# A change to a kernel

A Trainium2 kernel in raw Bass. Each change is traced through the code before it is run; then its result is given, and at the end why.

## The inputs

From the reference program:

~~~python
kernel_name = 'mk_decoder_postln_d1_seqx_r4_000eb5'
~~~

The reference program's inputs, by name, type and shape:

~~~text
x: float32 [1, 2048, 256]
ctx_1024: float32 [1, 1601, 256]
L0_attn_Wq: float32 [256, 512]
L0_attn_Wk: float32 [256, 512]
L0_attn_Wv: float32 [256, 512]
L0_attn_Wo: float32 [512, 256]
L0_attn_bo: float32 [256]
L0_xattn_Wq: float32 [256, 256]
L0_xattn_bq: float32 [256]
L0_xattn_Wk: float32 [256, 256]
L0_xattn_bk: float32 [256]
L0_xattn_Wv: float32 [256, 256]
L0_xattn_bv: float32 [256]
L0_xattn_Wo: float32 [256, 256]
L0_xattn_bo: float32 [256]
L0_ffn_gate_w: float32 [16, 256]
L0_ffn_w1: float32 [16, 128, 256]
L0_ffn_w3: float32 [16, 128, 256]
L0_ffn_w2: float32 [16, 256, 128]
L0_ffn_sw1: float32 [128, 256]
L0_ffn_sw3: float32 [128, 256]
L0_ffn_sw2: float32 [256, 128]
~~~

## The kernel

This version passes the check below. Parts that the changes do not touch are left out, as marked.

~~~python
from contextlib import ExitStack
import concourse.bass as bass
from concourse import mybir
F32 = mybir.dt.float32
BF16 = mybir.dt.bfloat16
F32R = mybir.dt.float32r
ALU = mybir.AluOpType
ACT = mybir.ActivationFunctionType
X = mybir.AxisListType.X
P = 128
SEQ, DIM = 2048, 256
KEYS = 1601
TILES = SEQ // P
CHUNK = 512
CHUNKS = SEQ // CHUNK
TPC = CHUNK // P
DK = DIM // P
S_HEADS, S_DH = 8, 64
S_HID = S_HEADS * S_DH
SF = S_HID // P
S_SCALE = S_DH ** -0.5
C_HEADS, C_DH = 16, 16
C_SCALE = C_DH ** -0.5
GROUP = 4
GROUPS = C_HEADS // GROUP
KT = -(-KEYS // P)
LASTK = KEYS - (KT - 1) * P
VW = P // GROUP
SPLIT = 6
LEVELS = 3
SROWS = SPLIT * C_DH
Q_LEVEL = (0, 0, 0, 1, 1, 2)
K_LEVEL = (0, 1, 2, 0, 1, 0)
PIECES = 4
PW = -(-KEYS // PIECES)
UNITS = TPC * GROUP * PIECES
SPLIT_STEPS = 6
LEAD = KT + 4
EXPERTS, HID, TOPK = 16, 128, 4
FFN = EXPERTS + 1
EW = 2 * DK * HID + DIM
W_SLOTS = 4
AHEAD = 3
GATE_FIRST = (CHUNKS - 1) * TPC
EPS = 1e-5
R3 = -(-(5 * 1024 + DK * KEYS + 3 * DK * DIM) // 8) * 8
def krows(kt):
    return P if kt < KT - 1 else LASTK
def buffer(G):
    return (G + 1) % GROUPS
def piece(n):
    at = 0 if n == 0 else PW + (n - 1) * (PW - 1)
    return at, PW if n == 0 else PW - 1
assert sum(piece(n)[1] for n in range(PIECES)) == KEYS and LASTK > 0
def decoder_layer(nc, a, out):
    with ExitStack() as ctx:
        def sb(name, shape, dt=F32):
            return ctx.enter_context(nc.sbuf_tensor(name, shape, dt))
        def sem(name):
            return ctx.enter_context(nc.semaphore(name))
        kparts_d = nc.dram_tensor("kparts_d", (LEVELS, DIM, KEYS), BF16).ap()
        qparts_d = nc.dram_tensor("qparts_d", (LEVELS, DIM, SEQ), BF16).ap()
        psum = ctx.enter_context(nc.psum_tensor("psum", [P, 8 * CHUNK], F32))
        def bank(n, w=1):
            return psum[:, n * CHUNK:(n + w) * CHUNK]
        MAX_BANKS = (3, 6, 7)
        ST_BANKS = 3
        x_sb = sb("x_sb", [P, TILES, DIM])
        numT = sb("numT", [P, CHUNK])
        attn = sb("attn", [P, TPC, GROUPS, GROUP, C_DH])
        attnT = sb("attnT", [P, DK, CHUNK])
        wo_c = sb("wo_c", [P, DK, DIM])
        den_rec = sb("den_rec", [P, TPC, GROUP, 1])
        ident = sb("ident", [P, P])
        ident_b = sb("ident_b", [P, P], BF16)
        half_neg = sb("half_neg", [P, TPC])
        stats = sb("stats", [P, TPC, 6])
        meanvar = sb("meanvar", [P, TPC, 2])
        var_eps = sb("var_eps", [P, TPC])
        rstd = sb("rstd", [P, TPC])
        bq_c = sb("bq_c", [P, DK])
        bk_c = sb("bk_c", [P, DK])
        small = sb("small", [P, 64])
        mpart = sb("mpart", [P, 2, TPC * GROUP, PIECES])
        negmax = sb("negmax", [P, TPC * GROUP])
        nres = sb("nres", [P, TPC * GROUP])
        mlev = sb("mlev", [P, TPC, LEVELS, GROUP], BF16)
        maxT = sb("maxT", [LEVELS * GROUP, 2, CHUNK], BF16)
        bo_row = sb("bo_row", [P, DIM])
        bv_row = sb("bv_row", [P, DIM])
        boc_row = sb("boc_row", [P, DIM])
        nkmax = sb("nkmax", [P, SF])
        ksum = sb("ksum", [P, SF])
        krec = sb("krec", [P, SF])
        gate_wT = sb("gate_wT", [P, DK, EXPERTS])
        logits, probs, zero_gate, gate_work, gate_equal, gate_count = (
            sb(name, [P, TILES, EXPERTS]) for name in
            ("logits", "probs", "zero_gate", "gate_work", "gate_equal", "gate_count"))
        top8 = sb("top8", [P, TILES, 8])
        gate_parts = sb("gate_parts", [P, TILES, 2, EXPERTS], F32R)
        sel_f = sb("sel_f", [P, EXPERTS])
        expert_sel = sb("expert_sel", [P, EXPERTS], F32R)
        tanh_h = sb("tanh_h", [P, 2, CHUNK])
        weighted = sb("weighted", [P, CHUNK])
        ffnT = attnT
        in_attention = ExitStack()
        def early(name, shape):
            return in_attention.enter_context(nc.sbuf_tensor(name, shape, F32))
        xT = early("xT", [P, DK, SEQ])
        region3 = early("region3", [P, R3])
        region1 = early("region1", [P, C_HEADS * (KEYS + 1) // 2 + KT * C_HEADS * VW])
        ekT = region1[:, 0:SF * SEQ].rearrange("p (f n) -> p f n", f=SF)
        v_s = region1[:, SF * SEQ:2 * SF * SEQ].rearrange("p (t n) -> p t n", t=TILES)
        KW = C_HEADS * KEYS // 2
        kstack = region1[:, 0:KW].bitcast(BF16).rearrange("p (h n) -> p h n", h=C_HEADS)
        vals = region1[:, KW:KW + KT * C_HEADS * VW].rearrange("p (t h w) -> p t h w", t=KT, h=C_HEADS)
        region2 = early("region2", [P, 4 * CHUNK // 2 * GROUP + 3 * GROUP * CHUNK])
        def r2(at, n):
            return region2[:, at:at + n]
        ek = r2(0, TILES * CHUNK).rearrange("p (t n) -> p t n", t=TILES)
        context = r2(TILES * CHUNK, SF * P).rearrange("p (f n) -> p f n", f=SF)
        kf = r2(0, DK * KEYS).rearrange("p (f n) -> p f n", f=DK)
        kres = r2(DK * KEYS, KEYS)
        kpart = r2(3 * KEYS + 1, 3 * KEYS + 3).bitcast(BF16)[:, 0:DK * LEVELS * KEYS].rearrange(
            "p (k f n) -> p k f n", k=LEVELS, f=DK)
        qexp = r2(0, 2 * S_HID).rearrange("p (b n) -> p b n", b=2)
        qnorm = r2(1024, 2 * S_HID).rearrange("p (b n) -> p b n", b=2)
        qsT = r2(2048, 2 * S_HID).rearrange("p (b n) -> p b n", b=2)
        resid = r2(3072, 2 * DIM).rearrange("p (b n) -> p b n", b=2)
        qf = r2(3584, DK * CHUNK)
        qres = r2(4608, DK * CHUNK)
        qpart = r2(5632, LEVELS * DK * CHUNK // 2).bitcast(BF16).rearrange("p (k n) -> p k n", k=LEVELS)
        qstack = r2(3 * GROUP * CHUNK, 4 * GROUP * CHUNK // 2).bitcast(BF16).rearrange("p (b h n) -> p b h n", b=4, h=GROUP)
        prob = r2(0, 3 * GROUP * CHUNK).rearrange("p (b h n) -> p b h n", b=3, h=GROUP)
        def r3(at, n, **k):
            return region3[:, at:at + n]
        wq_s, wk_s, wv_s = (r3(1024 * n, 1024).rearrange("p (k n) -> p k n", k=DK) for n in range(3))
        wo_s = r3(3072, 1024).rearrange("p (f n) -> p f n", f=SF)
        fold = r3(4096, 1024).rearrange("p (f n) -> p f n", f=SF)
        ctxT = r3(5120, DK * KEYS).rearrange("p (k n) -> p k n", k=DK)
        wq_c, wk_c, wv_c = (r3(5120 + DK * KEYS + 512 * n, 512).rearrange("p (k n) -> p k n", k=DK)
                            for n in range(3))
        in_attention.close()
        x2_hi = sb("x2_hi", [P, DK, SEQ], F32R)
        x2_lo = sb("x2_lo", [P, DK, SEQ], F32R)
        comb = sb("comb", [P, SEQ], F32R)
        w_raw = sb("w_raw", [P, W_SLOTS, EW])
        blend_s = sb("blend_s", [P, CHUNK])
        sb("rest_of_region3", [P, R3 - DK * SEQ - SEQ - W_SLOTS * EW - CHUNK])
        w_hi = sb("w_hi", [P, FFN, EW], F32R)
        w_lo = sb("w_lo", [P, FFN, EW], F32R)
        act_hi = sb("act_hi", [P, 2, CHUNK], F32R)
        act_lo = sb("act_lo", [P, 2, CHUNK], F32R)
        act_h = sb("act_h", [P, 2, CHUNK])
        silu_h = sb("silu_h", [P, CHUNK])
        def sems(*names):
            return [sem(n) for n in names]
        ld_xT, ld_wk, ld_wv, ld_wq, ld_wo, ld_x, ld_ctx, ld_cw, ld_bias, ld_woc = sems(
            "ld_xT", "ld_wk", "ld_wv", "ld_wq", "ld_wo", "ld_x", "ld_ctx", "ld_cw", "ld_bias", "ld_woc")
        (consts_ready, zeros_ready, x_biased, kT_ready, kmax_ready, k_exp, v_ready, v_copied, ekT_ready,
         ek_copied, ctx_ready, ctx_copied, fold_ready, fold_copied) = sems(
            "consts_ready", "zeros_ready", "x_biased", "kT_ready", "kmax_ready", "k_exp", "v_ready",
            "v_copied", "ekT_ready", "ek_copied", "ctx_ready", "ctx_copied", "fold_ready", "fold_copied")
        kc_ready, kc_copied, k_split, k_written, k_stacked, vc_ready, vc_copied = sems(
            "kc_ready", "kc_copied", "k_split", "k_written", "k_stacked", "vc_ready", "vc_copied")
        (q_ready, q_centred, q_exp, qn_ready, qT_ready, qT_copied, y_ready, y_read, b_var, b_rstd,
         x1_ready, x1T_ready, x1T_copied, qp_ready, qf_copied, q_split, q_written) = sems(
            "q_ready", "q_centred", "q_exp", "qn_ready", "qT_ready", "qT_copied", "y_ready", "y_read",
            "b_var", "b_rstd", "x1_ready", "x1T_ready", "x1T_copied", "qp_ready", "qf_copied", "q_split",
            "q_written")
        q_stacked = sems(*(f"q_stacked{g}" for g in range(GROUPS)))
        (max_scores, max_read, max_split, maxT_ready, maxT_copied, max_stacked, st_ready, p_ready,
         pv_done, num_copied, den_ready, attn_ready, co_ready, co_read, c_var, c_rstd, x2_ready, x2T_ready,
         x2T_copied) = sems(
            "max_scores", "max_read", "max_split", "maxT_ready", "maxT_copied", "max_stacked",
            "st_ready", "p_ready", "pv_done", "num_copied", "den_ready", "attn_ready", "co_ready", "co_read",
            "c_var", "c_rstd", "x2_ready", "x2T_ready", "x2T_copied")
        gate_centred, gate_exp, zero_ready = sems("gate_centred", "gate_exp", "zero_ready")
        ld_w = sems(*(f"ld_w{n}" for n in range(W_SLOTS)))
        w_hi_ready, w_lo_ready, x2_hi_ready, x2_lo_ready, logits_copied, comb_copied, gate_turned, gate_ready = sems(
            "w_hi_ready", "w_lo_ready", "x2_hi_ready", "x2_lo_ready", "logits_copied", "comb_copied",
            "gate_turned", "gate_ready")
        blend_ready, blend_copied, weighted_ready, act_ready, act_hi_ready, act_lo_ready = sems(
            "blend_ready", "blend_copied", "weighted_ready", "act_ready", "act_hi_ready", "act_lo_ready")
        sel_ready, x1_biased, attnT_ready, attnT_copied = sems("sel_ready", "x1_biased", "attnT_ready", "attnT_copied")
        (logits_ready, h_ready, tanh_ready, h_read,
         act_done, ffn_copied, ffnN_ready, ffnN_read, d_var, d_rstd, out_ready, out_written) = sems(
            "logits_ready", "h_ready", "tanh_ready",
            "h_read", "act_done", "ffn_copied", "ffnN_ready", "ffnN_read",
            "d_var", "d_rstd", "out_ready", "out_written")
        vec_step = sem("vec_step")
        pool_step = sem("pool_step")
        block = ctx.enter_context(nc.Block())
        def units_until(step):
            return min(CHUNKS * GROUPS * UNITS, -(-UNITS * (step + 1 + LEAD) // KT))
        STEPS = CHUNKS * GROUPS * KT
        @block.sync
        def _(sp):
            sp.dma_start(xT[:, :, :], a["xT"].rearrange("(k p) n -> p k n", p=P)).then_inc(ld_xT, 16)
            sp.dma_start(wv_s, a["L0_attn_Wv"].rearrange("(k p) n -> p k n", p=P)).then_inc(ld_wv, 16)
            sp.dma_start(ctxT, a["ctxT"].rearrange("(k p) n -> p k n", p=P)).then_inc(ld_ctx, 16)
            sp.dma_start(wq_s, a["L0_attn_Wq"].rearrange("(k p) n -> p k n", p=P)).then_inc(ld_wq, 16)
            for w, name in ((wq_c, "L0_xattn_Wq"), (wk_c, "L0_xattn_Wk"), (wv_c, "L0_xattn_Wv")):
                sp.dma_start(w, a[name].rearrange("(k p) n -> p k n", p=P)).then_inc(ld_cw, 16)
            sp.dma_start(wo_c[:, :, :], a["L0_xattn_Wo"].rearrange("(k p) n -> p k n", p=P)).then_inc(ld_woc, 16)
            sp.wait_ge(k_split, 1)
            for k in range(LEVELS):
                sp.dma_start(kparts_d[k].rearrange("(f p) n -> p f n", p=P), kpart[:, k]).then_inc(k_written, 16)
            sp.wait_ge(k_written, 16 * LEVELS)
            for b in range(SPLIT):
                sp.dma_start(kstack[C_DH * b:C_DH * b + C_DH, :, :],
                             kparts_d[K_LEVEL[b]].rearrange("(h d) n -> d h n", d=C_DH)).then_inc(k_stacked, 16)
            def load_weights(e):
                slot = e % W_SLOTS
                if e >= W_SLOTS:
                    sp.wait_ge(w_lo_ready, e - W_SLOTS + 1)
                for n, name in enumerate(("w1T", "w3T")):
                    src = a[name][:, e, :] if e < EXPERTS else a["s" + name]
                    sp.dma_start(w_raw[:, slot, n * DK * HID:(n + 1) * DK * HID].rearrange("p (k n) -> p k n", k=DK),
                                 src.rearrange("(k p) n -> p k n", p=P)).then_inc(ld_w[slot], 16)
                sp.dma_start(w_raw[:, slot, 2 * DK * HID:EW],
                             a["w2T"][:, e, :] if e < EXPERTS else a["sw2T"]).then_inc(ld_w[slot], 16)
            def stack_queries(G):
                c, g = divmod(G, GROUPS)
                if G == GROUPS - 1:
                    sp.wait_ge(q_written, 16 * CHUNKS)
                if G >= 4:
                    sp.wait_ge(st_ready, GROUP * KT * (G - 3))
                for b in range(SPLIT):
                    sp.dma_start(
                        qstack[C_DH * b:C_DH * b + C_DH, buffer(G), :, :],
                        qparts_d[Q_LEVEL[b], g * GROUP * C_DH:(g + 1) * GROUP * C_DH,
                                 c * CHUNK:(c + 1) * CHUNK].rearrange("(h d) n -> d h n", d=C_DH)
                    ).then_inc(q_stacked[g], 16)
            def stack_max(G):
                sp.wait_ge(maxT_copied, G + 1)
                for k in range(LEVELS):
                    sp.dma_start(qstack[SROWS + k:SROWS + k + 1, buffer(G), :, :],
                                 maxT[GROUP * k:GROUP * k + GROUP, G % 2, :]).then_inc(max_stacked, 16)
# ... lines 240 to 248 left out
            for G in range(n + 2):
# ... lines 250 to 253 left out
                if G == 2:
                    sp.wait_ge(vc_ready, KT)
                    for e in range(W_SLOTS):
                        load_weights(e)
# ... lines 258 to 266 left out
            def link(ins):
                n[0] += 1
                ins.then_inc(pool_step, 1)
                pool.wait_ge(pool_step, n[0])
# ... lines 271 to 292 left out
            def inverse_deviation(var, done, t, w):
                pool.wait_ge(var, t + 1)
                at = t % TPC if w == 1 else 0
                pool.tensor_tensor(rstd[:, at:at + w], var_eps[:, at:at + w], half_neg[:, 0:w],
                                   ALU.pow).then_inc(done, 1)
            def second_part_x2(c, k):
                pool.wait_ge(x2_hi_ready, DK * c + k + 1)
                part = (slice(None), k, slice(c * CHUNK, (c + 1) * CHUNK))
                pool.tensor_tensor(x2_lo[part], attnT[:, k, :], x2_hi[part].bitcast(F32),
                                   ALU.subtract).then_inc(x2_lo_ready, 1)
            def second_part_w(e):
                pool.wait_ge(w_hi_ready, e + 1)
                pool.tensor_tensor(w_lo[:, e, :], w_raw[:, e % W_SLOTS, :], w_hi[:, e, :].bitcast(F32),
                                   ALU.subtract).then_inc(w_lo_ready, 1)
# ... lines 307 to 324 left out
        def _(act):
# ... lines 326 to 371 left out
            def copy_max(G):
                act.wait_ge(maxT_ready, G + 1)
                if G >= 2:
                    act.wait_ge(max_stacked, 16 * LEVELS * (G - 1))
                act.activation(maxT[:, G % 2, :], bank(5).bitcast(BF16)[0:LEVELS * GROUP, 0:CHUNK],
                               ACT.Copy).then_inc(maxT_copied, 1)
            def copy_num(G):
                act.wait_ge(pv_done, KT * (G + 1))
                if G >= 1:
                    act.wait_ge(den_ready, G)
                act.activation(numT[:, :], bank(4), ACT.Copy).then_inc(num_copied, 1)
            def copy_attnT(c, k):
                act.wait_ge(attnT_ready, DK * c + k + 1)
                if c >= 1:
                    act.wait_ge(logits_ready, c)
                    act.wait_ge(x2_lo_ready, DK * c)
                act.activation(attnT[:, k, :], bank(5), ACT.Copy).then_inc(attnT_copied, 1)
            def copy_x2T(c, k):
                act.wait_ge(x2T_ready, DK * c + k + 1)
                if k == 0:
                    act.wait_ge(co_ready, 2 * (c + 1))
                act.activation(attnT[:, k, :], bank(5), ACT.Copy).then_inc(x2T_copied, 1)
                act.wait_ge(x2T_copied, DK * c + k + 1)
                act.activation(x2_hi[:, k, c * CHUNK:(c + 1) * CHUNK], attnT[:, k, :], ACT.Copy).then_inc(x2_hi_ready, 1)
            def copy_logits(c):
                act.wait_ge(logits_ready, c + 1)
                act.activation(logits[:, TPC * c:TPC * (c + 1), :].rearrange("p t e -> p (t e)"),
                               bank(5)[:, 0:TPC * EXPERTS], ACT.Copy).then_inc(logits_copied, 1)
            def exp_gate(call, lo, hi):
                act.wait_ge(gate_centred, call)
                act.activation(gate_work[:, lo:hi, :], gate_work[:, lo:hi, :], ACT.Exp).then_inc(gate_exp, 1)
            def first_part_w(e):
                act.wait_ge(ld_w[e % W_SLOTS], 16 * 3 * (e // W_SLOTS + 1))
                act.activation(w_hi[:, e, :], w_raw[:, e % W_SLOTS, :], ACT.Copy).then_inc(w_hi_ready, 1)
            copy_max(0)
            act.wait_ge(q_written, 16 * CHUNKS)
            for G in range(CHUNKS * GROUPS):
                c, g = divmod(G, GROUPS)
                for kt in range(KT):
                    s = KT * G + kt
                    r = krows(kt)
                    if s >= 3:
# ... lines 414 to 439 left out
            def copy_ffn(c):
                act.wait_ge(act_done, FFN * (c + 1))
                if c == 0:
                    act.wait_ge(logits_ready, CHUNKS)
                    act.wait_ge(x2_lo_ready, DK * CHUNKS)
                else:
                    act.wait_ge(ffnN_ready, 2 * c)
                for d in range(DK):
                    act.activation(ffnT[:, d, :], bank(6 + d), ACT.Copy).then_inc(ffn_copied, 1)
# ... lines 449 to 482 left out
        def _(pe):
# ... lines 484 to 502 left out
                                       start=(k == 0), stop=(k == DK - 1))
                    mm.then_inc(v_ready, 1)
                if t >= 1:
                    u = t - 1
                    pe.wait_ge(k_exp, 4)
                    if u >= 2:
                        pe.wait_ge(ek_copied, u - 1)
                    for f in range(SF):
                        mm = pe.transpose(bank(4 + u % 2)[:, f * P:(f + 1) * P], ekT[:, f, u * P:(u + 1) * P],
                                          ident[:, :])
                    mm.then_inc(ekT_ready, 1)
            pe.wait_ge(v_copied, TILES)
            pe.wait_ge(ek_copied, TILES)
            for f in range(SF):
                for t in range(TILES):
                    mm = pe.matmul(bank(6)[:, f * P:(f + 1) * P], v_s[:, t, f * P:(f + 1) * P],
                                   ek[:, t, f * P:(f + 1) * P], start=(t == 0), stop=(t == TILES - 1))
            mm.then_inc(ctx_ready, 1)
            pe.wait_ge(ld_ctx, 16)
            pe.wait_ge(ld_cw, 16 * 3)
            for f in range(DK):
                if f == 1:
                    pe.wait_ge(fold_copied, 1)
                for n in range(0, KEYS, CHUNK):
                    w = min(CHUNK, KEYS - n)
                    for k in range(DK):
                        mm = pe.matmul(bank(4 * f + n // CHUNK)[:, 0:w], wk_c[:, k, f * P:(f + 1) * P],
                                       ctxT[:, k, n:n + w], start=(k == 0), stop=(k == DK - 1))
                mm.then_inc(kc_ready, 1)
                if f == 0:
                    pe.wait_ge(ctx_copied, 2)
                    pe.wait_ge(ld_wo, 16)
                    for j in range(SF):
                        mm = pe.matmul(bank(4 + j // 2)[:, (j % 2) * DIM:(j % 2 + 1) * DIM], context[:, j, :],
                                       wo_s[:, j, :], start=True, stop=True)
                    mm.then_inc(fold_ready, 1)
            pe.wait_ge(ld_wq, 16)
            pe.wait_ge(kc_copied, 2)
            for i in range(TILES + 13):
                if i < TILES:
                    if i >= 2:
                        pe.wait_ge(q_centred, i - 1)
                    for k in range(DK):
                        mm = pe.matmul(bank(i % 2), xT[:, k, i * P:(i + 1) * P], wq_s[:, k, :],
                                       start=(k == 0), stop=(k == DK - 1))
                    mm.then_inc(q_ready, 1)
                t = i - 2
                if 0 <= t < TILES:
                    pe.wait_ge(qn_ready, t + 1)
                    if t >= 2:
                        pe.wait_ge(qT_copied, t - 1)
                    for f in range(SF):
                        mm = pe.transpose(bank(2 + t % 2)[:, f * P:(f + 1) * P],
                                          qnorm[:, t % 2, f * P:(f + 1) * P], ident[:, :])
                    mm.then_inc(qT_ready, 1)
                t = i - 3
                if 0 <= t < TILES:
                    pe.wait_ge(qT_copied, t + 1)
                    if t >= 1:
                        pe.wait_ge(y_read, t)
                    for f in range(SF):
                        mm = pe.matmul(bank(4)[:, 0:DIM], qsT[:, t % 2, f * P:(f + 1) * P], fold[:, f, :],
                                       start=(f == 0), stop=(f == SF - 1))
                    mm.then_inc(y_ready, 1)
                t = i - 6
                if 0 <= t < TILES:
                    pe.wait_ge(x1_ready, t + 1)
                    if t >= 1:
                        pe.wait_ge(x1T_copied, t)
                    for k in range(DK):
                        mm = pe.transpose(bank(5)[:, k * P:(k + 1) * P], x_sb[:, t, k * P:(k + 1) * P], ident[:, :])
                    mm.then_inc(x1T_ready, 1)
                if (i - 10) % TPC == 0 and 0 <= (i - 10) // TPC < CHUNKS:
                    c = (i - 10) // TPC
                    pe.wait_ge(x1T_copied, TPC * (c + 1))
                    if c >= 1:
                        pe.wait_ge(qf_copied, DK * c)
                    for f in range(DK):
                        for k in range(DK):
                            mm = pe.matmul(bank(6 + f), wq_c[:, k, f * P:(f + 1) * P],
                                           xT[:, k, c * CHUNK:(c + 1) * CHUNK], start=(k == 0), stop=(k == DK - 1))
                    mm.then_inc(qp_ready, 1)
                t = i - TILES
                if 0 <= t < KT:
                    if t == 0:
                        pe.wait_ge(q_centred, TILES)
                    if t >= 2:
                        pe.wait_ge(vc_copied, t - 1)
                    r = krows(t)
                    for k in range(DK):
                        mm = pe.matmul(bank(t % 2)[0:r, 0:DIM], ctxT[:, k, t * P:t * P + r], wv_c[:, k, :],
                                       start=(k == 0), stop=(k == DK - 1))
                    mm.then_inc(vc_ready, 1)
            def max_unit(u):
                G, v = divmod(u, UNITS)
                qt, rest = divmod(v, GROUP * PIECES)
                j, n = divmod(rest, PIECES)
                g = G % GROUPS
                at, w = piece(n)
                if v == 0:
                    pe.wait_ge(q_stacked[g], 16 * SPLIT * (G // GROUPS + 1))
                if u >= len(MAX_BANKS):
                    pe.wait_ge(max_read, u - len(MAX_BANKS) + 1)
                pe.matmul(bank(MAX_BANKS[u % len(MAX_BANKS)])[:, 0:w], qstack[0:SROWS, buffer(G), j, qt * P:(qt + 1) * P],
                          kstack[0:SROWS, g * GROUP + j, at:at + w], start=True, stop=True).then_inc(max_scores, 1)
            def turn_max(G):
                pe.wait_ge(max_split, G + 1)
                if G >= 1:
                    pe.wait_ge(maxT_copied, G)
                for t in range(TPC):
                    mm = pe.transpose(bank(5).bitcast(BF16)[0:LEVELS * GROUP, t * P:(t + 1) * P],
                                      mlev[:, t, :, :].rearrange("p k h -> p (k h)"), ident_b[:, :])
                mm.then_inc(maxT_ready, 1)
            def scores(s, j):
                G, kt = divmod(s, KT)
                g, r = G % GROUPS, krows(kt)
                n = GROUP * s + j
                if kt == 0 and j == 0:
                    pe.wait_ge(max_stacked, 16 * LEVELS * (G + 1))
                if n >= ST_BANKS:
                    pe.wait_ge(p_ready, n - ST_BANKS + 1)
                pe.matmul(bank(n % ST_BANKS)[0:r], kstack[0:SROWS + LEVELS, g * GROUP + j, kt * P:kt * P + r],
                          qstack[0:SROWS + LEVELS, buffer(G), j, :], start=True, stop=True).then_inc(st_ready, 1)
            def weigh(s):
                G, kt = divmod(s, KT)
                g, r = G % GROUPS, krows(kt)
                pe.wait_ge(p_ready, GROUP * (s + 1))
                if kt == 0 and G >= 1:
                    pe.wait_ge(num_copied, G)
                for j in range(GROUP):
                    mm = pe.matmul(bank(4)[VW * j:VW * (j + 1)], vals[0:r, kt, g * GROUP + j, :],
                                   prob[0:r, s % 3, j, :], start=(kt == 0), stop=(kt == KT - 1))
                mm.then_inc(pv_done, 1)
            def turn_num(G):
                pe.wait_ge(num_copied, G + 1)
                if G + 1 < CHUNKS * GROUPS:
                    pe.wait_ge(maxT_copied, G + 2)
                else:
                    pe.wait_ge(attn_ready, G)
                for t in range(TPC):
                    mm = pe.transpose(bank(5)[:, t * P:(t + 1) * P], numT[:, t * P:(t + 1) * P], ident[:, :])
                mm.then_inc(den_ready, 1)
            def turn_attn(c, k):
                pe.wait_ge(attn_ready, GROUPS * (c + 1))
                if k >= 1:
                    pe.wait_ge(attnT_copied, DK * c + k)
                for t in range(TPC):
                    mm = pe.transpose(bank(5)[:, t * P:(t + 1) * P],
                                      attn[:, t, 2 * k:2 * k + 2, :, :].rearrange("p g h d -> p (g h d)"), ident[:, :])
                mm.then_inc(attnT_ready, 1)
            def out_proj(c, half):
                n = 2 * c + half
                pe.wait_ge(attnT_copied, DK * (c + 1))
                if half == 1:
                    pe.wait_ge(co_read, n)
                if n == 0:
                    pe.wait_ge(ld_woc, 16)
                for q in range(2):
                    t = 2 * half + q
                    for k in range(DK):
                        mm = pe.matmul(bank(5)[:, q * DIM:(q + 1) * DIM], attnT[:, k, t * P:(t + 1) * P],
                                       wo_c[:, k, :], start=(k == 0), stop=(k == DK - 1))
                mm.then_inc(co_ready, 1)
            def turn_x2(c, k):
                pe.wait_ge(x2_ready, TPC * (c + 1))
                if k == 0 and c + 1 < CHUNKS:
                    pe.wait_ge(attn_ready, GROUPS * (c + 1) + 1)
                if k >= 1:
                    pe.wait_ge(x2T_copied, DK * c + k)
                for t in range(TPC):
                    mm = pe.transpose(bank(5)[:, t * P:(t + 1) * P],
                                      x_sb[:, TPC * c + t, k * P:(k + 1) * P], ident[:, :])
                mm.then_inc(x2T_ready, 1)
            def gate_logits(c):
                pe.wait_ge(x2T_copied, DK * (c + 1))
                if c == 0:
                    pe.wait_ge(ld_bias, 16 * 7)
                for t in range(TPC):
                    for k in range(DK):
                        mm = pe.matmul(bank(5)[:, t * EXPERTS:(t + 1) * EXPERTS], attnT[:, k, t * P:(t + 1) * P],
                                       gate_wT[:, k, :], start=(k == 0), stop=(k == DK - 1))
                mm.then_inc(logits_ready, 1)
            def turn_gate(call, lo, hi, banks):
                pe.wait_ge(gate_ready, call)
                for t in range(lo, hi):
                    n = t - lo
                    mm = pe.transpose(bank(banks[n // TPC])[0:2 * EXPERTS, n % TPC * P:(n % TPC + 1) * P],
                                      gate_parts[:, t, :, :].bitcast(F32).rearrange("p a e -> p (a e)"), ident[:, :])
                mm.then_inc(gate_turned, 1)
            pe.wait_ge(qf_copied, DK * CHUNKS)
            pe.wait_ge(vc_copied, KT)
            pe.wait_ge(k_stacked, 16 * SPLIT)
            pe.wait_ge(zeros_ready, 3)
            for u in range(units_until(-1)):
                max_unit(u)
            turn_max(0)
            for s in range(STEPS):
                G, kt = divmod(s, KT)
                c, g = divmod(G, GROUPS)
                units = list(range(units_until(s - 1), units_until(s)))
                for u in units[0:1]:
                    max_unit(u)
                scores(s, 0)
                scores(s, 1)
                for u in units[1:2]:
                    max_unit(u)
                scores(s, 2)
                for u in units[2:3]:
                    max_unit(u)
                if s >= 1:
                    weigh(s - 1)
                scores(s, 3)
                for u in units[3:]:
                    max_unit(u)
                if kt == 2 and G >= 1:
                    turn_num(G - 1)
                if g == 0 and c >= 1:
                    if kt in (4, 5):
                        turn_attn(c - 1, kt - 4)
                    if kt in (6, 7):
                        out_proj(c - 1, kt - 6)
                if g == 1 and c >= 1 and kt in (4, 5):
                    turn_x2(c - 1, kt - 4)
                if g == 1 and c >= 1 and kt == 6:
                    gate_logits(c - 1)
                if kt == 10 and G + 1 < CHUNKS * GROUPS:
                    if g == 0 and c >= 1:
                        pe.wait_ge(co_read, 2 * c)
                    elif g == 1 and c >= 1:
                        pe.wait_ge(logits_copied, c)
                    elif G >= 1:
                        pe.wait_ge(attn_ready, G)
                    turn_max(G + 1)
            weigh(STEPS - 1)
            turn_gate(1, 0, GATE_FIRST, MAX_BANKS)
            pe.wait_ge(sel_ready, 1)
            def blend(i):
                c, e = divmod(i, FFN)
                if e == 0:
                    pe.wait_ge(comb_copied, 3 if c == CHUNKS - 1 else 2)
                if i == 0:
                    pe.wait_ge(num_copied, CHUNKS * GROUPS)
                elif e < EXPERTS:
                    pe.wait_ge(blend_copied, EXPERTS * c + e)
                if e < EXPERTS:
                    pe.matmul(bank(4), expert_sel[0:2 * EXPERTS, e:e + 1].broadcast_to([2 * EXPERTS, P]),
                              comb[0:2 * EXPERTS, c * CHUNK:(c + 1) * CHUNK],
                              start=True, stop=True).then_inc(blend_ready, 1)
            def hidden(i):
                c, e = divmod(i, FFN)
                if i >= 2:
                    pe.wait_ge(h_read, i - 1)
                if c == 0:
                    pe.wait_ge(w_lo_ready, e + 1)
                if e == 0:
                    pe.wait_ge(x2_lo_ready, DK * (c + 1))
                for b in range(2):
                    for k in range(DK):
                        col = slice((b * DK + k) * HID, (b * DK + k + 1) * HID)
                        tok = (slice(None), k, slice(c * CHUNK, (c + 1) * CHUNK))
                        out_bank = bank(2 * (i % 2) + b)
                        pe.matmul(out_bank, w_hi[:, e, col], x2_hi[tok], start=(k == 0), stop=False)
                        pe.matmul(out_bank, w_hi[:, e, col], x2_lo[tok], start=False, stop=False)
                        mm = pe.matmul(out_bank, w_lo[:, e, col], x2_hi[tok], start=False, stop=(k == DK - 1))
                mm.then_inc(h_ready, 1)
            def second(i):
                c, e = divmod(i, FFN)
                if e == 0 and c >= 1:
                    pe.wait_ge(ffn_copied, DK * c)
                pe.wait_ge(act_hi_ready, i + 1)
                cols = [slice(2 * DK * HID + d * P, 2 * DK * HID + (d + 1) * P) for d in range(DK)]
                for d in range(DK):
                    pe.matmul(bank(6 + d), w_hi[:, e, cols[d]], act_hi[:, i % 2, :], start=(e == 0), stop=False)
                    pe.matmul(bank(6 + d), w_lo[:, e, cols[d]], act_hi[:, i % 2, :], start=False, stop=False)
                pe.wait_ge(act_lo_ready, i + 1)
                for d in range(DK):
                    mm = pe.matmul(bank(6 + d), w_hi[:, e, cols[d]], act_lo[:, i % 2, :],
                                   start=False, stop=(e == FFN - 1))
                mm.then_inc(act_done, 1)
            def turn_ffn(c, half):
                n = 2 * c + half
                pe.wait_ge(ffn_copied, DK * (c + 1))
                if n >= 1:
                    pe.wait_ge(ffnN_read, n)
                else:
                    pe.wait_ge(comb_copied, 3)
                for q in range(2):
                    t = 2 * half + q
                    for d in range(DK):
                        mm = pe.transpose(bank(5)[:, q * DIM + d * P:q * DIM + (d + 1) * P],
                                          ffnT[:, d, t * P:(t + 1) * P], ident[:, :])
                mm.then_inc(ffnN_ready, 1)
            for i in range(CHUNKS * FFN + 1):
                c, e = divmod(i, FFN)
                if i < CHUNKS * FFN:
                    blend(i)
                    hidden(i)
                if i >= 1:
                    second(i - 1)
                if i == 0:
                    turn_num(CHUNKS * GROUPS - 1)
                if i in (1, 2):
                    turn_attn(CHUNKS - 1, i - 1)
                if i in (3, 4):
                    out_proj(CHUNKS - 1, i - 3)
                if i in (6, 7):
                    turn_x2(CHUNKS - 1, i - 6)
                if i == 8:
                    gate_logits(CHUNKS - 1)
                if i == 12:
                    turn_gate(2, GATE_FIRST, TILES, (5,))
                if c >= 1 and c < CHUNKS and e in (2, 4):
                    turn_ffn(c - 1, e // 2 - 1)
            for half in range(2):
                turn_ffn(CHUNKS - 1, half)
        @block.vector
        def _(dve):
            n = [0]
            def link(ins):
                n[0] += 1
                ins.then_inc(vec_step, 1)
                dve.wait_ge(vec_step, n[0])
            for f in range(SF):
                dve.wait_ge(kT_ready, f + 1)
                dve.tensor_reduce(nkmax[:, f:f + 1], bank(4 * (f % 2), 4), X, ALU.max, negate=True).then_inc(kmax_ready, 1)
            for t in range(TILES):
                dve.wait_ge(v_ready, t + 1)
                dve.tensor_copy(v_s[:, t, :], bank(t % 4)).then_inc(v_copied, 1)
            dve.wait_ge(k_exp, SF)
            link(dve.reciprocal(krec[:, :], ksum[:, :]))
            dve.wait_ge(ctx_ready, 1)
            dve.wait_ge(zeros_ready, 1)
            for half in (0, S_DH):
                dve.tensor_copy(context[half:half + S_DH, :, half:half + S_DH],
                                bank(6)[half:half + S_DH, :].rearrange("p (f n) -> p f n", f=SF)
                                [:, :, half:half + S_DH]).then_inc(ctx_copied, 1)
            dve.wait_ge(fold_ready, 1)
            for j in range(SF):
                ins = dve.tensor_scalar(fold[:, j, :], bank(4 + j // 2)[:, (j % 2) * DIM:(j % 2 + 1) * DIM],
                                        krec[:, j:j + 1], S_SCALE, ALU.mult, ALU.mult)
            ins.then_inc(fold_copied, 1)
            for f in range(DK):
                dve.wait_ge(kc_copied, f + 1)
                link(dve.tensor_scalar(kf[:, f, :], kf[:, f, :], C_SCALE, None, ALU.mult))
                link(dve.tensor_copy(kpart[:, 0, f, :], kf[:, f, :]))
                link(dve.tensor_tensor(kres, kf[:, f, :], kpart[:, 0, f, :], ALU.subtract))
                link(dve.tensor_copy(kpart[:, 1, f, :], kres))
                link(dve.tensor_tensor(kres, kres, kpart[:, 1, f, :], ALU.subtract))
                ins = dve.tensor_copy(kpart[:, 2, f, :], kres)
                if f == DK - 1:
                    ins.then_inc(k_split, 1)
                else:
                    link(ins)
            dve.wait_ge(k_written, 16 * LEVELS)
            def norm_stats(r, at, last, signal):
                link(dve.bn_stats(stats[:, at, :], r))
                link(dve.bn_aggr(meanvar[:, at, :], stats[:, at, :]))
            qmax = [small[:, 32 * b:32 * b + S_HEADS] for b in range(2)]
            qsum = [small[:, 32 * b + 8:32 * b + 8 + S_HEADS] for b in range(2)]
            qrec = [small[:, 32 * b + 16:32 * b + 16 + S_HEADS] for b in range(2)]
            def heads(ap):
                return ap.rearrange("p (h d) -> p h d", h=S_HEADS)
            def spread(ap):
                return ap.rearrange("p (h o) -> p h o", o=1).broadcast_to([P, S_HEADS, S_DH])
            for i in range(TILES + 13):
                t = i - 4
                if 0 <= t < TILES:
                    dve.wait_ge(y_ready, t + 1)
                    dve.wait_ge(x_biased, t + 1)
                    if t >= 2:
                        dve.wait_ge(x1_ready, t - 1)
                    dve.tensor_tensor(resid[:, t % 2, :], bank(4)[:, 0:DIM], x_sb[:, t, :], ALU.add).then_inc(y_read, 1)
                    dve.wait_ge(y_read, t + 1)
                    norm_stats(resid[:, t % 2, :], t % TPC, None, None)
                    dve.tensor_scalar(var_eps[:, t % TPC:t % TPC + 1], meanvar[:, t % TPC, 1:2], EPS, None,
                                      ALU.add).then_inc(b_var, 1)
                t = i - 5
                if 0 <= t < TILES:
                    dve.wait_ge(b_rstd, t + 1)
                    dve.tensor_scalar(x_sb[:, t, :], resid[:, t % 2, :], meanvar[:, t % TPC, 0:1],
                                      rstd[:, t % TPC:t % TPC + 1], ALU.subtract, ALU.mult).then_inc(x1_ready, 1)
                if i < TILES:
                    dve.wait_ge(q_ready, i + 1)
                    if i >= 2:
                        dve.wait_ge(q_centred, i - 1)
                        dve.wait_ge(qn_ready, i - 1)
                    link(dve.tensor_reduce(qmax[i % 2], heads(bank(i % 2)), X, ALU.max))
                    dve.tensor_tensor(heads(qexp[:, i % 2, :]), heads(bank(i % 2)), spread(qmax[i % 2]),
                                      ALU.subtract).then_inc(q_centred, 1)
                t = i - 1
                if 0 <= t < TILES:
                    dve.wait_ge(q_exp, t + 1)
                    link(dve.tensor_reduce(qsum[t % 2], heads(qexp[:, t % 2, :]), X, ALU.add))
                    link(dve.reciprocal(qrec[t % 2], qsum[t % 2]))
                    if t >= 2:
                        dve.wait_ge(qT_ready, t - 1)
                    dve.tensor_tensor(heads(qnorm[:, t % 2, :]), heads(qexp[:, t % 2, :]), spread(qrec[t % 2]),
                                      ALU.mult).then_inc(qn_ready, 1)
                t = i - TILES
                if 0 <= t < KT:
                    r = krows(t)
                    if t == 0:
                        dve.wait_ge(zeros_ready, 3)
                        dve.wait_ge(ld_bias, 16 * 7)
                    dve.wait_ge(vc_ready, t + 1)
                    dve.tensor_tensor(vals[0:r, t, :, 0:C_DH],
                                      bank(t % 2)[0:r, 0:DIM].rearrange("p (h d) -> p h d", h=C_HEADS),
                                      bv_row[0:r, :].rearrange("p (h d) -> p h d", h=C_HEADS),
                                      ALU.add).then_inc(vc_copied, 1)
                if (i - 12) % TPC == 0 and 0 <= (i - 12) // TPC < CHUNKS:
                    c = (i - 12) // TPC
                    dve.wait_ge(qf_copied, DK * (c + 1))
                    if c >= 1:
                        dve.wait_ge(q_written, 16 * c)
                    link(dve.tensor_copy(qpart[:, 0, :], qf))
                    link(dve.tensor_tensor(qres, qf, qpart[:, 0, :], ALU.subtract))
                    link(dve.tensor_copy(qpart[:, 1, :], qres))
                    link(dve.tensor_tensor(qres, qres, qpart[:, 1, :], ALU.subtract))
                    dve.tensor_copy(qpart[:, 2, :], qres).then_inc(q_split, 1)
            def read_max(u):
                w = piece(u % PIECES)[1]
                dve.wait_ge(max_scores, u + 1)
                v = u % UNITS
                dve.tensor_reduce(mpart[:, u // UNITS % 2, v // PIECES, v % PIECES:v % PIECES + 1], bank(MAX_BANKS[u % len(MAX_BANKS)])[:, 0:w], X,
                                  ALU.max).then_inc(max_read, 1)
            def split_max(G, n):
# ... lines 929 to 931 left out
                if n == 0:
                    dve.wait_ge(max_read, UNITS * (G + 1))
                    ins = dve.tensor_reduce(negmax[:, :], mpart[:, G % 2, :, :], X, ALU.max, negate=True)
                elif n == 1:
# ... lines 936 to 944 left out
                else:
                    dve.tensor_copy(lev[2], res).then_inc(max_split, 1)
                if n < SPLIT_STEPS - 1:
                    link(ins)
            def divide(G):
                dve.wait_ge(den_ready, G + 1)
                num = bank(5).rearrange("p (t h w) -> p t h w", t=TPC, h=GROUP)
                link(dve.reciprocal(den_rec[:, :, :, :], num[:, :, :, C_DH:C_DH + 1]))
                if G >= GROUPS:
                    dve.wait_ge(attnT_ready, DK * (G // GROUPS))
                dve.tensor_tensor(attn[:, :, G % GROUPS, :, :], num[:, :, :, 0:C_DH],
                                  den_rec[:, :, :, :].broadcast_to([P, TPC, GROUP, C_DH]),
                                  ALU.mult).then_inc(attn_ready, 1)
            def add_residual(c, half, ready, read):
                k = 2 * c + half
                dve.wait_ge(ready, k + 1)
                at = TPC * c + 2 * half
                dve.tensor_tensor(x_sb[:, at:at + 2, :], bank(5).rearrange("p (t n) -> p t n", t=2),
                                  x_sb[:, at:at + 2, :], ALU.add).then_inc(read, 1)
                dve.wait_ge(read, k + 1)
                for q in range(2):
                    norm_stats(x_sb[:, at + q, :], 2 * half + q, None, None)
            def normalise(c, rsig, done):
                dve.wait_ge(rsig, c + 1)
                for t in range(TPC):
                    dve.tensor_scalar(x_sb[:, TPC * c + t, :], x_sb[:, TPC * c + t, :], meanvar[:, t, 0:1],
                                      rstd[:, t:t + 1], ALU.subtract, ALU.mult).then_inc(done, 1)
            def add_eps(sig):
                dve.tensor_scalar(var_eps[:, :], meanvar[:, :, 1], EPS, None, ALU.add).then_inc(sig, 1)
# ... lines 974 to 995 left out
            def reads(lo, hi, tail_chunk=None, tail_at=0):
                for u in range(lo, hi):
                    read_max(u)
                    if tail_chunk is not None and tail_at + u - lo < 11 + TPC:
                        chunk_tail(tail_chunk, tail_at + u - lo)
                    if u >= UNITS and u % UNITS < SPLIT_STEPS:
                        split_max(u // UNITS - 1, u % UNITS)
                    if u == CHUNKS * GROUPS * UNITS - 1:
                        for step in range(SPLIT_STEPS):
                            split_max(u // UNITS, step)
            def wide(ap, n):
                return ap.rearrange("p (t o) -> p t o", o=1).broadcast_to([P, n, EXPERTS])
            def gate_softmax(call, lo, hi):
                n = hi - lo
                one, work, p = small[:, 0:n], gate_work[:, lo:hi, :], probs[:, lo:hi, :]
                dve.wait_ge(logits_copied, hi // TPC)
                link(dve.tensor_reduce(one, logits[:, lo:hi, :], X, ALU.max))
                dve.tensor_tensor(work, logits[:, lo:hi, :], wide(one, n), ALU.subtract).then_inc(gate_centred, 1)
                dve.wait_ge(gate_exp, call)
                link(dve.tensor_reduce(one, work, X, ALU.add))
                link(dve.reciprocal(one, one))
                link(dve.tensor_tensor(p, work, wide(one, n), ALU.mult))
# ... lines 1018 to 1021 left out
                def flat(ap):
                    return ap.rearrange("p t e -> p (t e)")
# ... lines 1024 to 1048 left out
            for s in range(STEPS):
                G, kt = divmod(s, KT)
                c, g = divmod(G, GROUPS)
                lo, hi = units_until(s - 1), units_until(s)
# ... lines 1053 to 1114 left out
    def arr(x):
        return np.ascontiguousarray(x)
# ... lines 1117 to 1129 left out
def kernel(**inputs):
# ... lines 1131 to 1136 left out
    aps = {k: nc.dram_tensor(f"in_{k}", v.shape, mybir.dt.from_np(v.dtype), kind="ExternalInput").ap()
           for k, v in given.items()}
    out = nc.dram_tensor("out_dram", (SEQ, DIM), F32, kind="ExternalOutput").ap()
# ... lines 1140 to 1143 left out
~~~

## The check

Each version is built for the chip and then run in the instruction-level simulator with its race detector on. The run must end, and the outputs must be finite and agree with the reference within bounds. A version can fail by a data race, a semaphore race, a deadlock, NaN or inf, wrong values, a read of memory that it has not written, or a refusal by the build. The simulator fills memory that was never written with NaN and refuses most reads of bytes that still belong to an earlier tile.

## Change 1, to the kernel above

~~~diff
--- before.py
+++ after.py
@@ -35,7 +35,7 @@
 PW = -(-KEYS // PIECES)
 UNITS = TPC * GROUP * PIECES
 SPLIT_STEPS = 6
-LEAD = KT + 4
+LEAD = KT + 3
 EXPERTS, HID, TOPK = 16, 128, 4
 FFN = EXPERTS + 1
 EW = 2 * DK * HID + DIM
@@ -695,7 +695,8 @@
             pe.wait_ge(zeros_ready, 3)
             for u in range(units_until(-1)):
                 max_unit(u)
-            turn_max(0)
+                if u == UNITS + SPLIT_STEPS + 2:
+                    turn_max(0)
             for s in range(STEPS):
                 G, kt = divmod(s, KT)
                 c, g = divmod(G, GROUPS)
~~~

### Trace

1. Hunk one changes `LEAD = KT + 4` to `KT + 3`. It feeds `units_until`, and so how many `max_unit` calls on PE (banks 3, 6, 7, `max_scores`) precede each step. Hunk two moves `turn_max(0)` into the prologue loop, emitted when `u == UNITS + SPLIT_STEPS + 2`. It touches bank 5, `mlev`, `max_split` and `maxT_ready`.

2. Constants. KEYS = 1601 gives KT = 13 and LASTK = 65. UNITS = 4 * 4 * 4 = 64. LEAD goes from 17 to 16. `units_until(step)` is ceil(64 * (step + 17) / 13), so `units_until(-1)` = ceil(1024 / 13) = 79, where it had been ceil(1088 / 13) = 84.

3. Hunk two: is `turn_max(0)` emitted exactly once? The trigger is u = 64 + 6 + 2 = 72, and the loop runs u = 0..78, so it is emitted once, after `max_unit(72)`.

4. Hunk two: can its wait be met? `turn_max(0)` has `pe.wait_ge(max_split, 1)`. The increment is in `split_max(0, 5)`. In `reads`, `if u >= UNITS and u % UNITS < SPLIT_STEPS: split_max(u // UNITS - 1, u % UNITS)` runs it after `read_max(69)`. That read needs `max_scores` at 70, and PE has already issued units 0..72. `max_unit(72)` itself waits `max_read` >= 70, which `read_max(69)` supplies. The wait is met without any later PE instruction.

5. Does the earlier transpose disturb bank 5 or the max units? Units use banks 3, 6 and 7 only. Bank 5's last earlier user is the x1 transpose, drained through `x1T_copied` before the `qp_ready` matmuls and `pe.wait_ge(qf_copied, DK * CHUNKS)`. `copy_max(0)` on ACT waits `maxT_ready` >= 1 and stands before ACT's step loop. Units 73..78 follow and wait only on `max_read`. This move holds.

6. Hunk one, inside the step loop. At kt == 10 PE runs `turn_max(G + 1)`, whose first line is `pe.wait_ge(max_split, G + 2)`. Are enough units issued by then? For G = 0, s = 10: `units_until(10)` = ceil(64 * 27 / 13) = ceil(132.92) = 133. The units issued by the end of that step's unit calls are 0..132, and all of them precede the kt == 10 block in program order.

7. Which unit releases `max_split` = 2? `split_max(1, n)` runs for u = 128 + n, with n = u % 64. The increment sits in the branch `else: dve.tensor_copy(lev[2], res).then_inc(max_split, 1)`. `split_max` is partly left out, but the printed end fixes that branch as n = 5: it assigns no `ins`, and `if n < SPLIT_STEPS - 1: link(ins)` would need one for any n below 5. So the increment follows `read_max(133)`.

8. `read_max(133)` starts with `dve.wait_ge(max_scores, 134)`. Units 0..132 give only 133 increments. `max_unit(133)` belongs to s = 11, where `units_until(11)` = ceil(64 * 28 / 13) = 138, and that step is after `turn_max(1)` in PE's stream. PE waits in `turn_max(1)` for `max_split` >= 2; DVE waits in `read_max(133)` for `max_scores` >= 134, before it can reach `split_max(1, 5)`.

9. Is there an escape? The only other printed call of `split_max` is under `u == CHUNKS * GROUPS * UNITS - 1`, the very last unit, u = 1023. The DVE step-loop body is left out, but its `lo, hi` come from the same `units_until` and each `read_max(u)` waits for `max_scores` >= u + 1, so it cannot read a unit PE has not issued. A sequencer handles its waits in its own stream, so PE does not pass the unmet wait to reach `max_unit(133)`. Checking the old constant: ceil(64 * 28 / 13) = 138 at s = 10, which covers the 134 needed. The slack fell from 4 units to minus 1.

10. Does anything else stop PE before s = 10? The steps for G = 0 need `max_stacked` 48 from `copy_max(0)` and the stacking DMAs, then `p_ready` and `max_read`. None of these depends on unit 133. `turn_num`, `turn_attn` and `out_proj` need G >= 1 or c >= 1. For a middle G the shortfall is the same: 64G + 133 issued against 64G + 134 needed. At the last turn, G = 14, the count is 1029 capped to 1024, and the tail branch at u = 1023 covers `split_max(15)`, so that one would be free; it is never reached.

11. Weighing. The moved `turn_max(0)` is sound. The shorter lead leaves PE one unit short at the first kt == 10, and the cycle between `max_split` and `max_scores` is certain on every schedule. No earlier race or stale read follows from the changed lines. The forecast is a hang at step 10, with PE in `turn_max(1)` and DVE in `read_max(133)`.

Verdict before the run: it deadlocks (chance of passing: 3 in 100).

### Result

The version deadlocked.

~~~text
DeadlockException: Deadlock detected!
simulate(): machine quiescent with 34 timeline(s) still parked — deadlock:
  core 0 I-11759: parked on SemWait { wait: SyncWait { sync_type: semaphore, id: 152, ant_name: Some("max_scores"), wait_mode: sem_ge_imm, wait_value: Some(134), wait_reg: None }, receive_overhead_ns: 7 }
  core 0 I-123: parked on SemWait { wait: SyncWait { sync_type: semaphore, id: 156, ant_name: Some("maxT_copied"), wait_mode: sem_ge_imm, wait_value: Some(2), wait_reg: None }, receive_overhead_ns: 0 }
  core 0 I-4512: parked on SemWait { wait: SyncWait { sync_type: semaphore, id: 154, ant_name: Some("max_split"), wait_mode: sem_ge_imm, wait_value: Some(2), wait_reg: None }, receive_overhead_ns: 12 }
[cut]
~~~

## Trying a fix

Steps 6 to 9 found this fault: `max_split` 2 is PE's wait in `turn_max(1)`, `max_scores` 134 is DVE's in `read_max(133)`, and `LEAD` caused both. `maxT_copied` 2 only follows; the rest is cut. The last split step must need one unit fewer.

~~~diff
--- before.py
+++ after.py
@@ -1000,6 +1000,8 @@
                     if tail_chunk is not None and tail_at + u - lo < 11 + TPC:
                         chunk_tail(tail_chunk, tail_at + u - lo)
-                    if u >= UNITS and u % UNITS < SPLIT_STEPS:
+                    if u >= UNITS and u % UNITS < SPLIT_STEPS - 1:
                         split_max(u // UNITS - 1, u % UNITS)
+                    if u >= UNITS and u % UNITS == SPLIT_STEPS - 2:
+                        split_max(u // UNITS - 1, SPLIT_STEPS - 1)
                     if u == CHUNKS * GROUPS * UNITS - 1:
                         for step in range(SPLIT_STEPS):
~~~

Both last split steps now follow `read_max(64G + 132)`, so they need exactly the 64G + 133 units that PE has issued by kt == 10. `link` still orders step 4 before step 5, and the increment count is unchanged. The slack is zero. The remaining risk is a left-out wait in the DVE step loop or `chunk_tail` that now falls before the last read of step 10; that seems less likely than not. Chance of passing: 80 in 100.

The patched version passed the check.

The run confirms that `turn_max(1)` and every later turn can be met; the patched version was not run on a chip. It cures the cycle and keeps both parts of the change. It gives up the read between split steps 4 and 5. "Both last split steps now follow `read_max(64G + 132)`" and "The slack is zero" fail at G = 14, where `split_max(15)` follows unit 1023. PE's `kt == 10` block is another place to mend.

## Why change 1 failed

The rule that decides the case comes from the code: a wait whose increment needs a later instruction of the same engine's stream can never be met. Before the change these lines were protected by a count alone: the lead of 17 gave 138 units at s = 10, four more than the split needed. A chip would hang too (not run): the Trainium skill, in "Debugging Trainium Hangs", lists an unsatisfiable set of semaphore waits as a usual cause.

The trace in hindsight. The forecast of the trace was right, and steps 6 to 8 decided it. Step 6 misquotes the first line of `turn_max`: it is printed as `pe.wait_ge(max_split, G + 1)`, and becomes the caller's G + 2 only because the call passes G + 1; the value 2 is right.

Step 7 inferred from the printed end of `split_max` that the increment belongs to n = 5, and step 9 inferred the hidden DVE loop from `lo, hi`; the parked waits agree with both. Step 5's finding that the moved `turn_max(0)` is sound is supported: the parked `max_split` wait is that of `turn_max(1)`, and the patched version passes with the move in place.

To carry over. When a change shortens how far one engine's issue runs ahead, recount at each wait in that engine's stream how many units it has already issued against how many the other engine needs to raise the semaphore, including the last split step.
